# A change to a kernel

A Trainium2 kernel in raw Bass for eight cores. Each change is traced through the code before it is run; then its result is given, and at the end why.

## The inputs

From the reference program:

~~~python
kernel_name = 'mk_adaln_ffn_d4_seqx_r8_904e47'
~~~

The reference program's inputs, by name, type and shape, before any split over the cores:

~~~text
x: float32 [128, 32, 512]
cond_128: float32 [128, 128]
fside_S_0: float32 [32]
L0_cond_W0: float32 [128, 128]
L0_cond_b0: float32 [128]
L0_cond_W1: float32 [128, 128]
L0_cond_b1: float32 [128]
L0_cond_W2: float32 [128, 8]
L0_cond_b2: float32 [8]
L0_cond_weight: float32 [8, 32, 32, 1]
L0_cond_bias_k: float32 [8, 32]
L0_ffn_W: float32 [512, 512]
L0_ffn_bias: float32 [512]
L0_ffn_A: float32 [16, 16, 512]
L0_ffn_Bf: float32 [16, 512, 16]
L0_ffn_coeffs: float32 [16]
L0_ffn_scales: float32 [16]
L1_cond_weight: float32 [32, 8, 9]
L1_cond_c_weight: float32 [32, 128]
L1_ffn_router_w: float32 [4, 512]
L1_ffn_A: float32 [4, 16, 512]
L1_ffn_B: float32 [4, 512, 16]
L2_cond_W0: float32 [128, 128]
L2_cond_b0: float32 [128]
L2_cond_W1: float32 [128, 128]
L2_cond_b1: float32 [128]
L2_cond_W2: float32 [128, 8]
L2_cond_b2: float32 [8]
L2_cond_weight: float32 [8, 32, 32, 1]
L2_cond_bias_k: float32 [8, 32]
L2_ffn_weight: float32 [512, 512]
L2_ffn_bias: float32 [512]
L2_ffn_lora_A: float32 [3, 16, 512]
L2_ffn_lora_B: float32 [3, 512, 16]
L2_ffn_lora_start_indices: int32 [4]
L3_cond_weight: float32 [32, 8, 9]
L3_cond_c_weight: float32 [32, 128]
L3_ffn_inter_w: float32 [512, 2048]
L3_ffn_inter_b: float32 [2048]
L3_ffn_output_w: float32 [2048, 512]
L3_ffn_output_b: float32 [512]
~~~

## The kernel

This version passes the check below. Parts that the changes do not touch are left out, as marked.

~~~python
from contextlib import ExitStack
import numpy as np
import concourse.bass as bass
from concourse import mybir
F32 = mybir.dt.float32
F32R = mybir.dt.float32r
I32 = mybir.dt.int32
ALU = mybir.AluOpType
ACT = mybir.ActivationFunctionType
AXX = mybir.AxisListType.X
CORES = 8
P = 128
B_ALL, C, D = 128, 32, 512
B = B_ALL // CORES
ROWS = B * C
NB = P // C
T = B // NB
S = D // P
HALVES = 2
HR = ROWS // HALVES
HT = T // HALVES
# ... lines 22 to 26 left out
SHIFTS = 3
MK = 8
COND = 128
E0, R = 16, 16
ER = E0 * R // P
# ... lines 32 to 34 left out
R2 = E2 * R
# ... lines 36 to 41 left out
W0, W2 = 0, 1
PIECES = 2 + 2 * GROUPS
RAW_SLOTS, SPLIT_SLOTS, HID_SLOTS = 2, 4, 3
# ... lines 45 to 48 left out
def columns(*fields):
    at, n = {}, 0
    for name, width in fields:
        at[name] = slice(n, n + width)
        n += width
    return at, n
FIRST, FIRST_W = columns(
# ... lines 56 to 72 stand in the diff
    def __init__(self, eng, sem):
        self.eng, self.sem, self.n = eng, sem, 0
    def __call__(self, instruction):
        self.n += 1
        instruction.then_inc(self.sem, 1)
        self.eng.wait_ge(self.sem, self.n)
def program(nc, a, out):
    with ExitStack() as ctx:
        def sb(name, shape, dt=F32):
            return ctx.enter_context(nc.sbuf_tensor(name, shape, dt))
        def sem(name):
            return ctx.enter_context(nc.semaphore(name))
        def hi_lo(name, shape):
            return {part: sb(f"{name}_{part}", shape, F32R) for part in ("hi", "lo")}
        psum = ctx.enter_context(nc.psum_tensor("psum", [P, 8, 512], F32))
        first = sb("first_pack", [P, FIRST_W])
        mixp = sb("mix_pack", [P, MIXP_W])
        later = sb("later_pack", [P, LATER_W])
        lora = sb("lora_pack", [P, LORA_W])
        bands = sb("bands", [P, BANDS_W])
        ids = sb("ids", [R2, IDS_W], I32)
        merge = sb("merge_pack", [P, MERGE_W])
# ... lines 95 to 98 left out
        ones_r = sb("ones", [P, P], F32R)
# ... lines 100 to 103 left out
        att_tiles = sb("att_in_tile", [B, T, 2, MK])
        att = sb("att", [P, T, 2, MK])
# ... lines 106 to 113 left out
        mix = {n: sb(f"mix{n}", [P, T, P]) for n in (0, 2)}
        spread2 = sb("aggb_spread2", [R2, ROWS])
        ctxb = sb("context_bias", [P, 2, B])
        rows_all = sb("rows", [P, T * WIDE2])
        rows = rows_all[:, 0:T * D].rearrange("p (t d) -> p t d", t=T)
        z = rows_all[:].rearrange("p (t d) -> p t d", t=T)
        res = sb("residual", [P, B, S, C])
        act2 = hi_lo("turned", [P, S * ROWS])
        win = hi_lo("windows", [P, B, P + 2])
        raw = sb("piece_raw", [P, RAW_SLOTS, S, D])
        piece_all = {part: [sb(f"piece_{part}{n}", [P, S * (WIDE2 if n == W2 else D)], F32R)
# ... lines 125 to 133 stand in the diff
        gt = sb("above", [P, T, E1, E1])
        rank_of = sb("rank_of", [P, T, E1])
        top, den = sb("top_logit", [P, T]), sb("gate_sum", [P, T])
        gate = sb("gate", [P, T, E1])
# ... lines 138 to 144 stand in the diff
        count = sb("starts_passed", [R2, B])
# ... lines 146 to 154 stand in the diff
        att_placed, conv_turned = sem("att_placed"), sem("conv_turned")
        spread_done, z0_done, mixed0 = sem("spread_done"), sem("z0_done"), sem("mixed0")
        turned, convolved = sem("turned"), sem("convolved")
# ... lines 158 to 173 stand in the diff
        conv_based, gate_shifted, gated_done = sem("conv_based"), sem("gate_shifted"), sem("gated_done")
        att_ready, bias_split = sem("att_ready"), sem("bias_split")
# ... lines 176 to 183 stand in the diff
        rank_out = [merge[:, MERGE[f"Bf{e}"]] for e in range(ER)]
        scale = merge[:, MERGE["coef"]]
        condT = first[:, FIRST["condT"]]
        small_bands = bands[:], {k: v[:].rearrange("p n d f -> p (n d f)") for k, v in band.items()}
        small_loras = lora[:], {k: v[:] for k, v in low2.items()}
        small_a2 = (later[:, LATER["A2"]].rearrange("p (s f) -> p s f", s=S), {k: v[:, :, D:] for k, v in w2.items()})
        BANDS, A2S, LORAS = 1, 2, 3
        def bank_pair(h):
            return psum[:, 4 + 2 * h:6 + 2 * h, :].rearrange("p k (s r) -> p (k s) r", s=S // 2)
# ... lines 193 to 206 left out
        def midT_ps(h):
            return psum[0:R2, (7, 0)[h], 0:HR]
        def res_half(h):
            return res[:, h * HB:(h + 1) * HB].rearrange("p b s c -> p s b c")
        def input_part(v, k, h):
            return v[:].rearrange("p (s b c) -> p s b c", s=S, c=C)[:, 2 * k:2 * k + 2, h * HB:(h + 1) * HB]
        def by_batch(v):
            return v.rearrange("p (b c) -> p b c", c=C)
        def piece_part(part, n, q):
            return w2[part][:, q, 0:D] if n == W2 else piece[part][n % SPLIT_SLOTS][:, q]
        def half(h):
            return slice(h * HR, (h + 1) * HR)
        def tile(q):
            return slice(q * P, (q + 1) * P)
# ... lines 221 to 238 left out
        def _(sp):
            def load(name, dst):
                sp.dma_start(dst, a[name]).then_inc(loaded[name], 16)
# ... lines 242 to 244 left out
            def load_first(part):
                sp.dma_start(first[:, FIRST_PARTS[part]], a["first"][:, FIRST_PARTS[part]])\
                    .then_inc(loaded[part], 16)
            def load_merge(name):
                part = MERGE_PARTS[name]
                sp.dma_start(merge[:, part], a["merge"][:, part]).then_inc(loaded[name], 16)
            def load_x(h):
# ... lines 252 to 277 stand in the diff
            load_piece(down_piece(0))
            for n in range(4, PIECES):
                sp.wait_ge(piece_split, n - 2)
                load_piece(n)
            for s in range(S - 1):
                sp.wait_ge(out_done, s + 1)
                sp.dma_start(out[:, s], rows[:, s]).then_inc(out_stored, 16)
            for h in range(HALVES):
                sp.wait_ge(out_done, S + h)
                sp.dma_start(out[:, S - 1, half(h)], rows[:, S - 1, half(h)]).then_inc(out_stored, 16)
            sp.wait_ge(out_stored, 16 * (S + 1))
        @block.gpsimd
        def _(pool):
            link = Links(pool, pool_chain)
            nc.gpsimd.memset(ones, 1.0).then_inc(filled, 1)
            for part in ("hi", "lo"):
                for end in (0, P + 1):
# ... lines 295 to 306 stand in the diff
                    .then_inc(small_split, 1)
            def piece_low(n):
                for q in range(S):
                    pool.wait_ge(piece_hi, S * (n - 1) + q + 1)
                    part = {k: piece_part(k, n, q) for k in piece}
                    last = nc.gpsimd.tensor_tensor(part["lo"], raw[:, n % RAW_SLOTS, q], part["hi"].bitcast(F32),
# ... lines 313 to 319 stand in the diff
            pool.wait_ge(agg2_ready, 1)
            mixing_matrix(nc.gpsimd, 2)
            pool.wait_ge(bias_split, 1)
            bias_diagonal(nc.gpsimd, "hi").then_inc(diag_hi, 1)
            bias_diagonal(nc.gpsimd, "lo").then_inc(diag_lo, 1)
# ... lines 325 to 328 left out
            nc_sum(a2_sum[:], a2_sum[:], a2[:, 3], ALU.add).then_inc(a2_summed, 1)
            pool.wait_ge(x2_lo, 2 * HALVES)
# ... lines 331 to 333 left out
        def _(pe):
            def product(dst, lhsT, rhs, start=True, stop=True):
                return nc.tensor.matmul(dst, lhsT, rhs, start=start, stop=stop)
            TERMS = (("hi", "hi"), ("lo", "hi"), ("hi", "lo"))
            def turned_in(v, h):
                return {k: x[:].rearrange("p (s r) -> p s r", s=S)[:, :, half(h)] for k, x in v.items()}
# ... lines 340 to 343 left out
            def do_attention():
                pe.wait_ge(h_gelu, 2)
                for s, layer in enumerate((0, 2)):
                    last = product(psum[0:B, 2, s * MK:(s + 1) * MK], h1[:, s, :], first[:, FIRST[f"W2_{layer}"]])
                last.then_inc(att_done, 1)
# ... lines 349 to 414 stand in the diff
                    last = nc.tensor.transpose(win_ps(b // NB)[:, b % NB, :], res[:, b].rearrange("p s c -> p (s c)"),
                                               ident)
                    if b % NB == NB - 1:
                        last.then_inc(turned, 1)
            def do_conv(layer, q, terms=(0, 1, 2)):
                for n in terms:
                    i, j = TERMS[n]
                    pe.wait_ge(win_lo if j == "lo" else win_hi, T * layer + q + 1)
# ... lines 423 to 425 left out
                if 2 in terms:
                    last.then_inc(convolved, 1)
            def do_back(layer, q):
                pe.wait_ge(conv_based, T * layer + q + 1)
                for b in range(NB):
# ... lines 431 to 462 stand in the diff
            do_back(0, 0)
            do_conv(0, 2, (0, 1))
            do_back(0, 1)
            do_conv(0, 2, (2,))
            def do_feat(h):
                pe.wait_ge(conv_kept, HT * (h + 1))
# ... lines 469 to 531 left out
            pe.wait_ge(small_split, A2S)
# ... lines 533 to 535 left out
            pe.wait_ge(feat_kept, HALVES)
            do_z(1, (0,))
            do_delta(1)
# ... lines 539 to 555 stand in the diff
            do_adapters(1)
            do_conv(1, 0)
            do_turn(1, x3_done)
# ... lines 559 to 605 left out
                do_down(FK - 1, s).then_inc(summed, 1)
        @block.scalar
# ... lines 608 to 618 stand in the diff
                                                bias=first[:, FIRST[f"b{n}_{layer}"]])
                last.then_inc(h_gelu, 1)
# ... lines 621 to 652 stand in the diff
            act.wait_ge(bias_split, 1)
            for part, ready in (("hi", diag_hi), ("lo", diag_lo)):
                for t in range(T):
# ... lines 656 to 668 stand in the diff
                    act.wait_ge(down_done if n % 2 else up_done, FG * ((n - SPLIT_SLOTS - 2) // 2 + 1))
                for q in range(S):
                    nc.scalar.copy(piece_part("hi", n, q), raw[:, n % RAW_SLOTS, q]).then_inc(piece_hi, 1)
            def keep_conv(q):
                act.wait_ge(conv_turned, q + 1)
# ... lines 674 to 683 stand in the diff
                keep_win(0, q)
            small_high("lora", *small_loras)
# ... lines 686 to 709 left out
            def keep_z(t):
                act.wait_ge(z_done, t + 1)
                nc.scalar.copy(z[:, t, :].rearrange("p (i f) -> p i f", i=2), z_ps(t)).then_inc(z_kept, 1)
            def split_midT(h):
                act.wait_ge(midT_masked, h + 1)
                nc.scalar.copy(midS[0:R2, half(h)], midT[:, half(h)]).then_inc(midT_hi, 1)
            act.wait_ge(filled, 6)
# ... lines 717 to 719 left out
            split_x2(1)
# ... lines 721 to 727 stand in the diff
            piece_high(up_piece(0))
# ... lines 729 to 731 left out
            def conv3_high(q):
                act.wait_ge(conv_turned, T + q + 1)
                nc.scalar.copy(act2["hi"][:].rearrange("p (j r) -> p j r", j=S)[:, :, tile(q)]
                               .rearrange("p j (b o) -> p b j o", o=C), back_ps(q)).then_inc(conv3_hi, 1)
# ... lines 736 to 740 left out
            for f in range(FK):
# ... lines 742 to 744 left out
                nc.scalar.activation(hidden[:, f % 2], up_ps(f), ACT.Gelu_apprx_tanh,
                                     bias=later[:, LATER["interb"]][:, f:f + 1]).then_inc(gelu, 1)
# ... lines 747 to 749 left out
                nc.scalar.copy(hid["hi"][:, f % HID_SLOTS], hidden[:, f % 2]).then_inc(hid_hi, 1)
# ... lines 751 to 753 left out
        def _(dve):
# ... lines 755 to 773 stand in the diff
                    .unsqueeze(1).to_broadcast([P, T, 2, MK]), att[:], ALU.mult))
                link(nc.vector.tensor_reduce(aggb[:], bk_prod[:], AXX, ALU.add))
                link(nc.vector.tensor_copy(aggb_part["hi"][:], aggb[:]))
# ... lines 777 to 798 stand in the diff
                first[0:B, FIRST["b2"]].rearrange("p (n k) -> p n k", n=2), ALU.add))
# ... lines 800 to 807 stand in the diff
            link(nc.vector.tensor_tensor(att16[:], att16[:], att_sum[:].unsqueeze(2).to_broadcast([B, 2, MK]),
                                         ALU.mult))
            nc.vector.tensor_tensor(
# ... lines 811 to 835 stand in the diff
            for n in range(4):
                start = idf[:, IDS["starts"]][:, n:n + 1]
# ... lines 838 to 858 stand in the diff
                                        win["hi"][:, quad(q), 1:P + 1].bitcast(F32), ALU.subtract)\
                    .then_inc(win_lo, 1)
            def add_context(layer, q):
# ... lines 862 to 864 left out
                nc.vector.tensor_tensor(conv_pre[:, q % 2], conv_ps(q),
# ... lines 866 to 878 stand in the diff
            add_context(0, 0)
            dve.wait_ge(prod2_ready, 1)
            nc.vector.tensor_reduce(agg[:], prod, AXX, ALU.add).then_inc(agg2_ready, 1)
# ... lines 882 to 914 left out
            def x2(h):
# ... lines 916 to 919 left out
                for k in range(2):
# ... lines 921 to 923 left out
                    nc.vector.tensor_tensor(part["lo"], res_half(h)[:, 2 * k:2 * k + 2], part["hi"].bitcast(F32),
                                            ALU.subtract).then_inc(x2_lo, 1)
# ... lines 926 to 931 left out
            x2(1)
# ... lines 933 to 939 stand in the diff
                                        chosen[:, h * HB:(h + 1) * HB].unsqueeze(2).to_broadcast([R2, HB, C]),
                                        ALU.mult).then_inc(midT_masked, 1)
            def split_mid(h):
                dve.wait_ge(midT_hi, h + 1)
                nc.vector.tensor_tensor(midS[P // 2:P // 2 + R2, half(h)], midT[:, half(h)],
                                        midS[0:R2, half(h)].bitcast(F32), ALU.subtract).then_inc(midT_lo, 1)
# ... lines 946 to 965 stand in the diff
            x3(1)
# ... lines 967 to 974 left out
                nc.vector.tensor_tensor(part["lo"], back_ps(q), part["hi"].bitcast(F32), ALU.subtract)\
# ... lines 976 to 984 left out
                nc.vector.tensor_tensor(hid["lo"][:, slot], hidden[:, f % 2], hid["hi"][:, slot].bitcast(F32),
                                        ALU.subtract).then_inc(hid_lo, 1)
# ... lines 987 to 998 left out
def shared_inputs(i):
# ... lines 1000 to 1004 left out
        for layer in (0, 2):
            f[f"b{n}_{layer}"] = i[f"L{layer}_cond_b{n}"].reshape(P, 1)
    f["b2"] = np.tile(np.concatenate([i["L0_cond_b2"], i["L2_cond_b2"]]), (P, 1))
    part = np.arange(P)
    f["cw1"], f["cw3"] = (np.tile(i[f"L{n}_cond_c_weight"].T, (1, S)) for n in (1, 3))
    f["fside"] = np.tile(i["fside_S_0"], S).reshape(P, 1)
# ... lines 1011 to 1026 left out
    later = {"bias0": i["L0_ffn_bias"].reshape(P, S), "bias2": i["L2_ffn_bias"].reshape(P, S),
# ... lines 1028 to 1035 left out
    bands = np.zeros((S, C, 2, SHIFTS, S, C), np.float32)
    for n, layer in enumerate((1, 3)):
# ... lines 1038 to 1050 left out
    pieces = [turned_weight(i["L0_ffn_W"]), turned_weight(i["L2_ffn_weight"])]
    for n in range(GROUPS):
        pieces += [up[n], down[n]]
    def pack(fields, at, rows=P):
# ... lines 1055 to 1058 left out
def core_inputs(i, shared, core):
    own = slice(core * B, (core + 1) * B)
    x = by_position(i["x"][own])
    f, at = shared["first"]
    fields = dict(f, condT=i["cond_128"][own].T)
    ids = np.concatenate([shared["starts"], np.arange(core * B, (core + 1) * B, dtype=np.int32)])
# ... lines 1065 to 1070 stand in the diff
    from concourse.bacc import Bacc
    from concourse.bass_utils import run_bass_kernel_spmd
    i = {n: np.asarray(v) for n, v in inputs.items()}
    shared = shared_inputs(i)
    maps = [{f"in_{n}": v for n, v in core_inputs(i, shared, core).items()} for core in range(CORES)]
# ... lines 1076 to 1080 left out
    got = run_bass_kernel_spmd(nc, maps, core_ids=list(range(CORES)))
    turned = [got.results[core]["out"].reshape(P, S, B, C) for core in range(CORES)]
    return np.concatenate([y.transpose(2, 3, 0, 1).reshape(B, C, D) for y in turned])
~~~

## The check

Each version is built for the chip and then run in the instruction-level simulator with its race detector on. The run must end, and the outputs must be finite and agree with the reference within bounds. A version can fail by a data race, a semaphore race, a deadlock, NaN or inf, wrong values, a read of memory that it has not written, or a refusal by the build. The simulator fills memory that was never written with NaN and refuses most reads of bytes that still belong to an earlier tile.

## Change 1, to the kernel above

~~~diff
--- before.py
+++ after.py
@@ -56,17 +56,17 @@
     ("condT", B), ("W0_0", P), ("W0_2", P), ("b0_0", 1), ("b0_2", 1), ("W1_0", P), ("W1_2", P), ("b1_0", 1),
     ("b1_2", 1), ("W2_0", MK), ("W2_2", MK), ("b2", 2 * MK), ("in_tile", T), ("place", P), ("cw1", P), ("cw3", P),
     ("fside", 1))
-FIRST_PARTS = {"first": slice(0, FIRST["W1_0"].start), "second": slice(FIRST["W1_0"].start, FIRST["cw1"].start),
-               "third": slice(FIRST["cw1"].start, FIRST_W)}
-MIXP, MIXP_W = columns(("mask", NB), ("bk0", MK), ("bk2", MK), ("wk0", C * MK), ("wk2", C * MK), ("ident", P),
+FIRST_PARTS = {"first": slice(0, FIRST["cw1"].start), "third": slice(FIRST["cw1"].start, FIRST_W)}
+MIXP, MIXP_W = columns(("mask", NB), ("bk0", MK), ("bk2", MK), ("wk0", C * MK), ("ident", P), ("wk2", C * MK),
                        ("adapter", 1), ("lower", E1 * E1))
+MIXP_PARTS = {"mix_a": slice(0, MIXP["wk2"].start), "mix_b": slice(MIXP["wk2"].start, MIXP_W)}
 MERGE, MERGE_W = columns(("coef", ER), ("scal", ER), ("Bf0", D), ("A0", D), ("Bf1", D), ("A1", D))
 MERGE_PARTS = {"merge0": slice(0, MERGE["A0"].stop), "merge1": slice(MERGE["Bf1"].start, MERGE_W)}
 LATER, LATER_W = columns(("bias0", S), ("bias2", S), ("outb", S), ("interb", FK), ("A1", S * NF1), ("A2", S * R2))
 LORA, LORA_W = columns(("B1", D), ("B2", D))
 BANDS_W = 2 * SHIFTS * P
 WIDE2 = D + R2
-WARM = 11
+WARM = 10
 SUM_W = 16
 IDS, IDS_W = columns(("starts", 4), ("batch", B))
 class Links:
@@ -125,9 +125,6 @@
                             for n in range(SPLIT_SLOTS)] for part in ("hi", "lo")}
         piece = {part: [t[:, 0:PIECE].rearrange("p (s f) -> p s f", s=S) for t in tiles]
                  for part, tiles in piece_all.items()}
-        low_rank = {part: {"A": tiles[-1][:, 0:ER * D].rearrange("p (e d) -> p e d", e=ER),
-                           "Bf": tiles[-1][:, ER * D:2 * ER * D].rearrange("p (e d) -> p e d", e=ER)}
-                    for part, tiles in piece_all.items()}
         w2 = {part: tiles[W2][:].rearrange("p (s f) -> p s f", s=S) for part, tiles in piece_all.items()}
         feat = sb("features", [P, T, NF1])
         ge = sb("not_below", [P, T, E1, E1])
@@ -138,7 +135,7 @@
         gated = sb("gated", [P, T, E1, R])
         gatedT = sb("gatedT", [P, ROWS], F32R)
         w_sum, a2_sum = sb("chunks_summed", [P, D]), sb("a2_summed", [P, R2])
-        sums = {n: sb(f"weight_sums{n}", [P, S + 1]) for n in (0, 2)}
+        sums = sb("weight_sums", [P, S + 1])
         midT = conv_pre[0:R2, 1].rearrange("p b m -> p (b m)")
         midS = sb("midT_split", [P, ROWS], F32R)
         idf = sb("ids_float", [R2, IDS_W])
@@ -146,9 +143,9 @@
         chosen = sb("adapter_chosen", [R2, B])
         hid = {part: sb(f"hidden_{part}", [P, HID_SLOTS, ROWS], F32R) for part in ("hi", "lo")}
         diag = {n: {part: t[:, n // 2] for part, t in hid.items()} for n in (0, 2)}
-        loaded = {n: sem(f"{n}_loaded") for n in ("first", "second", "third", "mixp", "merge0", "merge1",
+        loaded = {n: sem(f"{n}_loaded") for n in ("first", "third", "mix_a", "mix_b", "merge0", "merge1", "xr",
                                                   "x0", "x1", "later", "lora", "bands", "ids")}
-        w0_loaded = [sem(f"w0_loaded{q}") for q in range(S)]
+        w0_loaded = [sem(f"w0_loaded{n}") for n in range(2)]
         piece_loaded = [sem(f"piece_loaded{n}") for n in range(RAW_SLOTS)]
         out_stored = sem("out_stored")
         h_done, ctx_done, att_done, merged = sem("h_done"), sem("ctx_done"), sem("att_done"), sem("merged")
@@ -158,16 +155,16 @@
         feat_done, sums_done, gated_turned = sem("feat_done"), sem("sums_done"), sem("gated_turned")
         delta, z_done, mid_mixed = sem("delta"), sem("z_done"), sem("mid_mixed")
         mixed2, up_done, down_done, summed = sem("mixed2"), sem("up_done"), sem("down_done"), sem("out_summed")
-        a_hi, h_gelu, att_exp, spread_kept = sem("a_hi"), sem("h_gelu"), sem("att_exp"), sem("spread_kept")
+        h_gelu, att_exp, spread_kept = sem("h_gelu"), sem("att_exp"), sem("spread_kept")
         agg2_ready, prod2_ready, bias_added = sem("agg2_ready"), sem("prod2_ready"), sem("bias_added")
         w2_summed, a2_summed = sem("w2_summed"), sem("a2_summed")
-        w0_hi, x_hi, z0_kept, win_hi = sem("w0_hi"), sem("x_hi"), sem("z0_kept"), sem("win_hi")
+        w0_hi, x_hi, win_hi = sem("w0_hi"), sem("x_hi"), sem("win_hi")
         gate_exp, gatedT_hi, sums_kept = sem("gate_exp"), sem("gatedT_hi"), sem("sums_kept")
         x2_hi, z_kept, midT_hi = sem("x2_hi"), sem("z_kept"), sem("midT_hi")
         conv_kept, feat_kept, conv3_hi = sem("conv_kept"), sem("feat_kept"), sem("conv3_hi")
         gelu, hid_hi = sem("gelu"), sem("hid_hi")
         piece_hi, small_hi = sem("piece_hi"), sem("small_hi")
-        bf_hi, bf_lo, x_lo = sem("bf_hi"), sem("bf_lo"), sem("x_lo")
+        bf_scaled, x_lo = sem("bf_scaled"), sem("x_lo")
         ctx_kept, att_kept, att_shifted = sem("ctx_kept"), sem("att_kept"), sem("att_shifted")
         mix_ready, diag_hi, diag_lo = sem("mix_ready"), sem("bias_diagonal_hi"), sem("bias_diagonal_lo")
         w0_added, x1_done, win_lo = sem("w0_added"), sem("x1_done"), sem("win_lo")
@@ -176,8 +173,8 @@
         gatedT_lo, x2_done, x2_lo = sem("gatedT_lo"), sem("x2_done"), sem("x2_lo")
         midT_masked, midT_lo, x3_done = sem("midT_masked"), sem("midT_lo"), sem("x3_done")
         conv3_lo, hid_lo, out_done, chain = sem("conv3_lo"), sem("hid_lo"), sem("out_done"), sem("vector_chain")
-        filled, a_lo, w0_lo = sem("filled"), sem("a_lo"), sem("w0_lo")
-        small_split, w_summed, pool_chain = sem("small_split"), sem("w_summed"), sem("gpsimd_chain")
+        filled, w0_lo = sem("filled"), sem("w0_lo")
+        small_split, pool_chain = sem("small_split"), sem("gpsimd_chain")
         piece_split = sem("piece_split")
         ident = mixp[:, MIXP["ident"]]
         rank_in = [merge[:, MERGE[f"A{e}"]] for e in range(ER)]
@@ -252,26 +249,29 @@
                 x = a["xT"][:, h * S * HR:(h + 1) * S * HR]
                 sp.dma_start(res[:, h * HB:(h + 1) * HB].rearrange("p b s c -> p (b s c)"), x)\
                     .then_inc(loaded[f"x{h}"], 16)
-            def load_w0(q):
-                sp.dma_start(raw[:, W0, q], a["pieces"][W0][:, q * D:(q + 1) * D]).then_inc(w0_loaded[q], 16)
+            def load_mix(name):
+                part = MIXP_PARTS[name]
+                sp.dma_start(mixp[:, part], a["mixp"][:, part]).then_inc(loaded[name], 16)
+            def load_w0(n):
+                sp.dma_start(raw[:, W0, 2 * n:2 * n + 2].rearrange("p s f -> p (s f)"),
+                             a["pieces"][W0][:, 2 * n * D:2 * (n + 1) * D]).then_inc(w0_loaded[n], 16)
+            load_first("first")
             load_merge("merge0")
-            load_first("first")
-            load_first("second")
             load_merge("merge1")
-            load_x(0)
-            load_w0(0)
-            load_x(1)
-            for q in range(1, S):
-                load_w0(q)
-            load("mixp", mixp[:])
+            load_mix("mix_a")
+            load("xr", rows_all[:, 0:T * D])
+            for n in range(2):
+                load_w0(n)
+            for h in range(HALVES):
+                load_x(h)
+            load("bands", bands[:])
             load_first("third")
-            load("ids", ids[:])
             load("later", later[:])
-            load("bands", bands[:])
+            load_mix("mix_b")
             load_piece(W2)
             load("lora", lora[:])
+            load("ids", ids[:])
             sp.wait_ge(w0_lo, S)
-            sp.wait_ge(w_summed, 1)
             load_piece(up_piece(0))
             sp.wait_ge(piece_split, W2)
             sp.wait_ge(w2_summed, 1)
@@ -295,12 +295,6 @@
                     nc.gpsimd.memset(win[part][:, :, end:end + 1].bitcast(F32), 0.0).then_inc(filled, 1)
             nc.gpsimd.memset(midS[:].bitcast(F32), 0.0).then_inc(filled, 1)
             nc_sum = nc.gpsimd.tensor_tensor
-            pool.wait_ge(w0_added, 2)
-            link(nc_sum(w_sum[:], raw[:, W0, 0], raw[:, W0, 1], ALU.add))
-            pool.wait_ge(w0_added, 3)
-            link(nc_sum(w_sum[:], w_sum[:], raw[:, W0, 2], ALU.add))
-            pool.wait_ge(w0_added, 4)
-            nc_sum(w_sum[:], w_sum[:], raw[:, W0, 3], ALU.add).then_inc(w_summed, 1)
             def small_low(n, src, parts):
                 pool.wait_ge(small_hi, n)
                 nc.gpsimd.tensor_tensor(parts["lo"], src, parts["hi"].bitcast(F32), ALU.subtract)\
@@ -313,7 +307,9 @@
                                                    ALU.subtract)
                 last.then_inc(piece_split, 1)
             pool.wait_ge(mix_ready, 1)
+            pool.wait_ge(w0_lo, S)
             small_low(BANDS, *small_bands)
+            pool.wait_ge(loaded["mix_b"], 16)
             mixing_products(nc.gpsimd, 1, 2).then_inc(prod2_ready, 1)
             piece_low(W2)
             small_low(A2S, *small_a2)
@@ -349,66 +345,56 @@
             def keep_warm(n):
                 for _ in range(n):
                     product(psum[:, 7, 0:P], ones, ones)
-            def merge_term(e, n):
-                u, v = TERMS[n]
-                pe.wait_ge(a_lo if u == "lo" else a_hi, e + 1)
-                pe.wait_ge(bf_lo if v == "lo" else bf_hi, e + 1)
+            def merge_rank(e):
+                pe.wait_ge(bf_scaled, e + 1)
                 for q in range(S):
-                    last = product(psum[:, 4 + q, :], low_rank[u]["A"][:, e, q * P:(q + 1) * P],
-                                   low_rank[v]["Bf"][:, e, :], e == 0 and n == 0, e == ER - 1 and n == 2)
-                    if e == ER - 1 and n == 2:
+                    last = product(psum[:, 4 + q, :], rank_in[e][:, tile(q)], rank_out[e], e == 0, e == ER - 1)
+                    if e == ER - 1:
                         last.then_inc(merged, 1)
-            def spread_bias(layer, bank):
+            def spread_bias(layer, bank, alone):
                 pe.wait_ge(diag_hi, layer // 2 + 1)
                 product(psum[:, bank, :], ones_r[:], diag[layer]["hi"], True, False)
                 pe.wait_ge(diag_lo, layer // 2 + 1)
-                product(psum[:, bank, :], ones_r[:], diag[layer]["lo"], False, True)\
-                    .then_inc(spread_done, 1)
-            def do_sums(layer, bank):
-                if layer == 2:
-                    pe.wait_ge(w2_summed, 1)
-                    pe.wait_ge(a2_summed, 1)
-                else:
-                    pe.wait_ge(w_summed, 1)
-                for s in range(S + layer // 2):
+                return product(psum[:, bank, :], ones_r[:], diag[layer]["lo"], False, alone)
+            def do_sums(bank):
+                pe.wait_ge(w2_summed, 1)
+                pe.wait_ge(a2_summed, 1)
+                for s in range(S + 1):
                     w = w_sum[:, s * P:(s + 1) * P] if s < S else a2_sum[:]
                     last = product(psum[0:w.shape[1], bank, s * SUM_W:(s + 1) * SUM_W], w, ones[:, 0:SUM_W])
                 last.then_inc(sums_done, 1)
             pe.wait_ge(filled, 1)
             keep_warm(WARM)
-            for n in range(3):
-                merge_term(0, n)
             pe.wait_ge(loaded["first"], 16)
             hidden_layer(0, lambda s: condT)
-            merge_term(1, 0)
-            pe.wait_ge(loaded["second"], 16)
+            keep_warm(2)
             pe.wait_ge(h_gelu, 1)
             hidden_layer(1, lambda s: h0[:, s, :])
-            merge_term(1, 1)
+            keep_warm(2)
             do_attention()
-            merge_term(1, 2)
-            def do_z0(k, tiles):
-                for terms in ((0, 2), (1,)):
-                    for t in tiles:
-                        x = turned_in(act2, t // HT)
-                        for n in terms:
-                            i, j = TERMS[n]
-                            pe.wait_ge(w0_lo if i == "lo" else w0_hi, k + 1)
-                            pe.wait_ge(x_lo if j == "lo" else x_hi, 2 * (t // HT) + k // 2 + 1)
-                            last = product(psum[:, t, :], x[j][:, k, t % HT * P:(t % HT + 1) * P],
-                                           piece[i][W0][:, k], k == 0 and n == 0, k == S - 1 and n == 1)
-                        if k == S - 1 and n == 1:
-                            last.then_inc(z0_done, 1)
-            def do_mix0(h):
-                pe.wait_ge(z0_kept, HT * (h + 1))
-                if h:
-                    pe.wait_ge(bias_added, HALVES)
+            pe.wait_ge(loaded["merge0"], 16)
+            merge_rank(0)
+            pe.wait_ge(att_ready, 1)
+            product(psum[:, 3, 0:T * 2 * MK], first[0:B, FIRST["place"]],
+                    att_tiles[:].rearrange("p t n k -> p (t n k)")).then_inc(att_placed, 1)
+            pe.wait_ge(loaded["merge1"], 16)
+            merge_rank(1)
+            def do_mix0(s):
+                for t in range(T):
+                    last = product(psum[:, s, tile(t)], rows[:, t, tile(s)], mix[0][:, t, :], False, t == T - 1)
+                last.then_inc(mixed0, 1)
+            def do_z0(h, k, n):
+                i, j = TERMS[n]
+                pe.wait_ge(w0_lo if i == "lo" else w0_hi, k + 1)
+                pe.wait_ge(x_lo if j == "lo" else x_hi, k + 1)
                 for s in range(S):
-                    for t in range(HT):
-                        last = product(bank_pair(h)[:, s, t * P:(t + 1) * P],
-                                       rows[:, HT * h + t, s * P:(s + 1) * P], mix[0][:, HT * h + t, :])
-                    if s % 2:
-                        last.then_inc(mixed0, 1)
+                    if h == 0 and k == 0 and n == 0:
+                        pe.wait_ge(w0_added, s + 1)
+                    last = product(psum[:, 4 + s, half(h)], piece[i][W0][:, k, tile(s)],
+                                   act2[j][:, k * ROWS + h * HR:k * ROWS + (h + 1) * HR],
+                                   k == 0 and n == 0, k == S - 1 and n == 2)
+                    if k == S - 1 and n == 2:
+                        last.then_inc(z0_done, 1)
             def do_turn(h, ready):
                 pe.wait_ge(ready, S * (h + 1))
                 for b in range(h * HB, (h + 1) * HB):
@@ -431,32 +417,30 @@
                     last = nc.tensor.transpose(back_ps(q)[:, b].rearrange("p j o -> p (j o)"),
                                                conv_pre[:, q % 2, b], ident)
                 last.then_inc(conv_turned, 1)
-            do_z0(0, range(HT))
-            pe.wait_ge(att_shifted, 1)
-            do_z0(0, range(HT, T))
-            do_z0(1, range(T))
-            pe.wait_ge(att_ready, 1)
-            pe.wait_ge(w0_added, 2)
-            product(psum[:, 4, 0:T * 2 * MK], first[0:B, FIRST["place"]],
-                    att_tiles[:].rearrange("p t n k -> p (t n k)")).then_inc(att_placed, 1)
-            do_z0(2, range(T))
+            pe.wait_ge(att_kept, 1)
+            for s in range(S):
+                spread_bias(0, s, False)
+            pe.wait_ge(mix_ready, 1)
+            pe.wait_ge(loaded["xr"], 16)
+            for s in range(S):
+                do_mix0(s)
+            for k in range(S):
+                for n in range(3):
+                    do_z0(0, k, n)
+            pe.wait_ge(x_lo, S)
             pe.wait_ge(loaded["third"], 16)
             for s in range(2):
-                last = product(psum[:, 5, s * B:(s + 1) * B], first[:, FIRST[("cw1", "cw3")[s]]], condT)
+                last = product(psum[:, 0, s * B:(s + 1) * B], first[:, FIRST[("cw1", "cw3")[s]]], condT)
             last.then_inc(ctx_done, 1)
-            pe.wait_ge(w0_added, S)
-            spread_bias(0, 6)
-            do_sums(0, 7)
-            do_z0(3, range(T))
-            pe.wait_ge(mix_ready, 1)
-            pe.wait_ge(ctx_kept, 1)
-            do_mix0(0)
-            pe.wait_ge(sums_kept, 1)
-            do_mix0(1)
+            for k in range(S):
+                for n in range(3):
+                    do_z0(1, k, n)
             do_turn(0, x1_done)
             pe.wait_ge(small_split, BANDS)
             pe.wait_ge(filled, 5)
+            pe.wait_ge(x1_done, S + 1)
             do_conv(0, 0, (0, 1))
+            pe.wait_ge(ctx_kept, 1)
             do_turn(1, x1_done)
             do_conv(0, 0, (2,))
             do_conv(0, 1)
@@ -539,17 +523,17 @@
             do_z(1, (1,))
             do_z(2)
             pe.wait_ge(x2_done, 2 * S)
-            spread_bias(2, 6)
-            do_sums(2, 4)
+            spread_bias(2, 6, True).then_inc(spread_done, 1)
+            do_sums(4)
             pe.wait_ge(mix_ready, 2)
             do_mid_mix(0)
             do_z(3)
-            pe.wait_ge(sums_kept, 2)
+            pe.wait_ge(sums_kept, 1)
             do_mix2(0, range(S - 1))
             do_mid_mix(1)
             do_mix2(0, range(S - 1, S))
             do_adapters(0)
-            pe.wait_ge(bias_added, 2 * HALVES)
+            pe.wait_ge(bias_added, HALVES)
             pe.wait_ge(spread_kept, 1)
             do_mix2(1, range(S))
             do_turn(0, x3_done)
@@ -608,11 +592,8 @@
         def _(act):
             act.wait_ge(filled, 1)
             nc.scalar.activation(scratch[:, 0:1], ones[:, 0:1], ACT.Gelu)
-            for e in range(ER):
-                act.wait_ge(loaded[f"merge{e}"], 16)
-                nc.scalar.copy(low_rank["hi"]["A"][:, e, :], rank_in[e]).then_inc(a_hi, 1)
             def gelu_layer(n):
-                act.wait_ge(loaded[("first", "second")[n]], 16)
+                act.wait_ge(loaded["first"], 16)
                 act.wait_ge(h_done, n + 1)
                 for s, layer in enumerate((0, 2)):
                     last = nc.scalar.activation((h0, h1)[n][:, s, :], psum[:, n, s * B:(s + 1) * B], ACT.Gelu,
@@ -621,32 +602,22 @@
             def w0_high(q):
                 act.wait_ge(w0_added, q + 1)
                 nc.scalar.copy(piece["hi"][W0][:, q], raw[:, W0, q]).then_inc(w0_hi, 1)
-            def x_high(k, h):
-                act.wait_ge(loaded[f"x{h}"], 16)
-                nc.scalar.copy(input_part(act2["hi"], k, h), res_half(h)[:, 2 * k:2 * k + 2]).then_inc(x_hi, 1)
+            def x_high(s):
+                act.wait_ge(mixed0, s + 1)
+                nc.scalar.copy(act2["hi"][:, s * ROWS:(s + 1) * ROWS], psum[:, s, :]).then_inc(x_hi, 1)
             gelu_layer(0)
             gelu_layer(1)
             nc.scalar.activation(scratch[:, 0:1], ones[:, 0:1], ACT.Exp)
-            x_high(0, 0)
-            x_high(1, 0)
-            w0_high(0)
             act.wait_ge(att_shifted, 1)
             nc.scalar.activation(att16[:], att16[:], ACT.Exp).then_inc(att_exp, 1)
-            x_high(0, 1)
-            w0_high(1)
-            x_high(1, 1)
-            w0_high(2)
-            w0_high(3)
             def keep_spread2(bank):
-                act.wait_ge(spread_done, 2)
+                act.wait_ge(spread_done, 1)
                 nc.scalar.copy(spread2[:], psum[0:R2, bank, :]).then_inc(spread_kept, 1)
-            def keep_sums(layer, bank):
-                act.wait_ge(sums_done, layer // 2 + 1)
-                kept = nc.scalar.copy(sums[layer][:, 0:S], psum[:, bank, 0:S * SUM_W]
-                                      .rearrange("p (s f) -> p s f", s=S)[:, :, 0])
-                if layer == 2:
-                    kept = nc.scalar.copy(sums[layer][0:R2, S:S + 1], psum[0:R2, bank, S * SUM_W:S * SUM_W + 1])
-                kept.then_inc(sums_kept, 1)
+            def keep_sums(bank):
+                act.wait_ge(sums_done, 1)
+                nc.scalar.copy(sums[:, 0:S], psum[:, bank, 0:S * SUM_W].rearrange("p (s f) -> p s f", s=S)[:, :, 0])
+                nc.scalar.copy(sums[0:R2, S:S + 1], psum[0:R2, bank, S * SUM_W:S * SUM_W + 1])\
+                    .then_inc(sums_kept, 1)
             def small_high(name, src, parts):
                 act.wait_ge(loaded[name], 16)
                 nc.scalar.copy(parts["hi"], src).then_inc(small_hi, 1)
@@ -656,13 +627,21 @@
                     last = nc.scalar.activation(diag[0][part][:, t * P:(t + 1) * P], ident, ACT.Copy,
                                                 scale=aggb_part[part][:, t, 0:1].bitcast(F32))
                 last.then_inc(ready, 1)
+            w0_high(0)
+            x_high(0)
+            w0_high(1)
+            x_high(1)
+            w0_high(2)
+            x_high(2)
+            x_high(3)
+            w0_high(3)
             def keep_win(layer, q):
                 act.wait_ge(turned, T * layer + q + 1)
                 nc.scalar.copy(win["hi"][:, quad(q), 1:P + 1], win_ps(q)).then_inc(win_hi, 1)
             def piece_high(n):
                 act.wait_ge(piece_loaded[n % RAW_SLOTS], 16 * ((n + 1) // RAW_SLOTS))
                 if n == W0 + SPLIT_SLOTS:
-                    act.wait_ge(z0_done, T)
+                    act.wait_ge(z0_done, HALVES * S)
                 elif n == W2 + SPLIT_SLOTS:
                     act.wait_ge(z_done, T)
                 elif n > W2 + SPLIT_SLOTS:
@@ -674,10 +653,6 @@
                 nc.scalar.copy(conv[:, :, tile(q)].rearrange("p j (b o) -> p b j o", o=C), back_ps(q))\
                     .then_inc(conv_kept, 1)
             small_high("bands", *small_bands)
-            keep_sums(0, 7)
-            for t in range(T):
-                act.wait_ge(z0_done, t + 1)
-                nc.scalar.copy(rows[:, t], psum[:, t, :]).then_inc(z0_kept, 1)
             piece_high(W2)
             small_high("later", *small_a2)
             for q in range(T):
@@ -721,7 +696,7 @@
             keep_z(1)
             keep_z(2)
             keep_spread2(6)
-            keep_sums(2, 4)
+            keep_sums(4)
             split_midT(0)
             keep_z(3)
             split_midT(1)
@@ -755,19 +730,11 @@
             link = Links(dve, chain)
             dve.wait_ge(loaded["merge0"], 16)
             link(nc.vector.tensor_tensor(scale, scale, merge[:, MERGE["scal"]], ALU.mult))
-            def split_merge(e):
+            def scale_rank(e):
                 dve.wait_ge(loaded[f"merge{e}"], 16)
-                nc.vector.tensor_scalar(low_rank["hi"]["Bf"][:, e], rank_out[e], scale[:, e:e + 1], None,
-                                        ALU.mult).then_inc(bf_hi, 1)
-                dve.wait_ge(a_hi, e + 1)
-                nc.vector.tensor_tensor(low_rank["lo"]["A"][:, e, :], rank_in[e],
-                                        low_rank["hi"]["A"][:, e, :].bitcast(F32), ALU.subtract).then_inc(a_lo, 1)
-                dve.wait_ge(bf_hi, e + 1)
-                nc.vector.scalar_tensor_tensor(out=low_rank["lo"]["Bf"][:, e], in0=rank_out[e],
-                                               scalar=scale[:, e:e + 1], in1=low_rank["hi"]["Bf"][:, e].bitcast(F32),
-                                               op0=ALU.mult, op1=ALU.subtract).then_inc(bf_lo, 1)
-            split_merge(0)
-            split_merge(1)
+                nc.vector.tensor_scalar(rank_out[e], rank_out[e], scale[:, e:e + 1], None, ALU.mult)\
+                    .then_inc(bf_scaled, 1)
+            scale_rank(0)
             def mixed_biases():
                 link(nc.vector.tensor_tensor(
                     bk_prod[:], mixp[:, MIXP["bk0"].start:MIXP["bk2"].stop].rearrange("p (n k) -> p n k", n=2)
@@ -777,22 +744,19 @@
                 nc.vector.tensor_tensor(aggb_part["lo"][:], aggb[:], aggb_part["hi"][:].bitcast(F32),
                                         ALU.subtract).then_inc(bias_split, 1)
             def add_low_rank(q):
-                dve.wait_ge(w0_loaded[q], 16)
+                dve.wait_ge(w0_loaded[q // 2], 16)
                 dve.wait_ge(merged, q + 1)
                 nc.vector.tensor_tensor(raw[:, W0, q], psum[:, 4 + q, :], raw[:, W0, q], ALU.add).then_inc(w0_added, 1)
             def weight_low(q):
                 dve.wait_ge(w0_hi, q + 1)
                 nc.vector.tensor_tensor(piece["lo"][W0][:, q], raw[:, W0, q], piece["hi"][W0][:, q].bitcast(F32),
                                         ALU.subtract).then_inc(w0_lo, 1)
-            def x_low(k, h):
-                dve.wait_ge(x_hi, 2 * h + k + 1)
-                nc.vector.tensor_tensor(input_part(act2["lo"], k, h), res_half(h)[:, 2 * k:2 * k + 2],
-                                        input_part(act2["hi"], k, h).bitcast(F32), ALU.subtract).then_inc(x_lo, 1)
-            x_low(0, 0)
-            add_low_rank(0)
-            x_low(1, 0)
-            weight_low(0)
-            dve.wait_ge(loaded["second"], 16)
+            def x_low(s):
+                dve.wait_ge(x_hi, s + 1)
+                part = slice(s * ROWS, (s + 1) * ROWS)
+                nc.vector.tensor_tensor(act2["lo"][:, part], psum[:, s, :], act2["hi"][:, part].bitcast(F32),
+                                        ALU.subtract).then_inc(x_lo, 1)
+            dve.wait_ge(loaded["first"], 16)
             dve.wait_ge(att_done, 1)
             link(nc.vector.tensor_tensor(
                 att16[:], psum[0:B, 2, 0:2 * MK].rearrange("p (n k) -> p n k", n=2),
@@ -800,8 +764,7 @@
             link(nc.vector.tensor_reduce(att_top[:], att16[:], AXX, ALU.max))
             nc.vector.tensor_tensor(att16[:], att16[:], att_top[:].unsqueeze(2).to_broadcast([B, 2, MK]),
                                     ALU.subtract).then_inc(att_shifted, 1)
-            x_low(0, 1)
-            add_low_rank(1)
+            scale_rank(1)
             dve.wait_ge(att_exp, 1)
             link(nc.vector.tensor_reduce(att_sum[:], att16[:], AXX, ALU.add))
             link(nc.vector.reciprocal(att_sum[:], att_sum[:]))
@@ -811,25 +774,24 @@
                 att_tiles[:], att16[:].unsqueeze(1).to_broadcast([B, T, 2, MK]),
                 first[0:B, FIRST["in_tile"]].unsqueeze(2).unsqueeze(3).to_broadcast([B, T, 2, MK]), ALU.mult)\
                 .then_inc(att_ready, 1)
-            weight_low(1)
-            x_low(1, 1)
-            add_low_rank(2)
-            weight_low(2)
-            add_low_rank(3)
-            weight_low(3)
             dve.wait_ge(att_placed, 1)
-            nc.vector.tensor_copy(att[:], psum[:, 4, 0:T * 2 * MK].rearrange("p (t n k) -> p t n k", t=T, n=2))\
+            nc.vector.tensor_copy(att[:], psum[:, 3, 0:T * 2 * MK].rearrange("p (t n k) -> p t n k", t=T, n=2))\
                 .then_inc(att_kept, 1)
-            dve.wait_ge(loaded["mixp"], 16)
+            dve.wait_ge(loaded["mix_a"], 16)
             dve.wait_ge(att_kept, 1)
             mixed_biases()
             link(mixing_products(nc.vector, 0, 0))
             link(nc.vector.tensor_reduce(agg[:], prod, AXX, ALU.add))
             mixing_matrix(nc.vector, 0)
-            dve.wait_ge(loaded["third"], 16)
-            dve.wait_ge(ctx_done, 1)
-            nc.vector.tensor_scalar(ctxb[:], psum[:, 5, 0:2 * B].rearrange("p (n b) -> p n b", n=2),
-                                    first[:, FIRST["fside"]], None, ALU.add).then_inc(ctx_kept, 1)
+            for q in range(S):
+                add_low_rank(q)
+            for q in range(2):
+                x_low(q)
+                weight_low(q)
+            x_low(2)
+            weight_low(2)
+            x_low(3)
+            weight_low(3)
             dve.wait_ge(loaded["ids"], 16)
             link(nc.vector.tensor_copy(idf[:], ids[:]))
             batch = idf[:, IDS["batch"]]
@@ -838,21 +800,25 @@
                 link(nc.vector.tensor_scalar(count[:], batch, start, None, ALU.is_ge) if n == 0 else
                      nc.vector.scalar_tensor_tensor(out=count[:], in0=batch, scalar=start, in1=count[:],
                                                     op0=ALU.is_ge, op1=ALU.add))
+            dve.wait_ge(loaded["mix_b"], 16)
             link(nc.vector.tensor_scalar(chosen[:], count[:], mixp[0:R2, MIXP["adapter"]], None, ALU.is_equal))
-            def add_mixed_bias(layer, h):
+            dve.wait_ge(ctx_done, 1)
+            nc.vector.tensor_scalar(ctxb[:], psum[:, 0, 0:2 * B].rearrange("p (n b) -> p n b", n=2),
+                                    first[:, FIRST["fside"]], None, ALU.add).then_inc(ctx_kept, 1)
+            def add_mixed_bias(h):
                 for s in range(S):
                     last = nc.vector.scalar_tensor_tensor(
                         out=res_half(h)[:, s], in0=by_batch(psum[:, 6, half(h)]),
-                        scalar=sums[layer][:, s:s + 1], in1=res_half(h)[:, s], op0=ALU.mult, op1=ALU.add)
+                        scalar=sums[:, s:s + 1], in1=res_half(h)[:, s], op0=ALU.mult, op1=ALU.add)
                 last.then_inc(bias_added, 1)
-            def residual(h, s, bias, done):
-                nc.vector.scalar_tensor_tensor(out=res_half(h)[:, s], in0=by_batch(bank_pair(h)[:, s, :]),
-                                               scalar=later[:, LATER[bias]][:, s:s + 1], in1=res_half(h)[:, s],
-                                               op0=ALU.add, op1=ALU.add).then_inc(done, 1)
-            def x1(h, chunks):
-                for s in chunks:
-                    dve.wait_ge(mixed0, 2 * h + s // 2 + 1)
-                    residual(h, s, "bias0", x1_done)
+            def residual(h, s, src, bias, done):
+                nc.vector.scalar_tensor_tensor(out=res_half(h)[:, s], in0=by_batch(src), scalar=later[:, LATER[bias]][:, s:s + 1],
+                                               in1=res_half(h)[:, s], op0=ALU.add, op1=ALU.add).then_inc(done, 1)
+            def x1(h):
+                dve.wait_ge(loaded[f"x{h}"], 16)
+                for s in range(S):
+                    dve.wait_ge(z0_done, S * h + s + 1)
+                    residual(h, s, psum[:, 4 + s, half(h)], "bias0", x1_done)
             def split_win(layer, q):
                 dve.wait_ge(win_hi, T * layer + q + 1)
                 nc.vector.tensor_tensor(win["lo"][:, quad(q), 1:P + 1], win_ps(q),
@@ -866,13 +832,8 @@
                                         ctxb[:, layer, quad(q)].unsqueeze(2).to_broadcast([P, NB, P]), ALU.add)\
                     .then_inc(conv_based, 1)
             dve.wait_ge(loaded["later"], 16)
-            dve.wait_ge(sums_kept, 1)
-            dve.wait_ge(spread_done, 1)
-            add_mixed_bias(0, 0)
-            add_mixed_bias(0, 1)
-            dve.wait_ge(bias_added, HALVES)
-            x1(0, range(S))
-            x1(1, range(S))
+            x1(0)
+            x1(1)
             dve.wait_ge(filled, 5)
             for q in range(T):
                 split_win(0, q)
@@ -933,7 +894,7 @@
             def mask_mid(h):
                 dve.wait_ge(mid_mixed, h + 1)
                 link(nc.vector.scalar_tensor_tensor(out=midT[:, half(h)], in0=spread2[:, half(h)],
-                                                    scalar=sums[2][0:R2, S:S + 1], in1=midT_ps(h), op0=ALU.mult,
+                                                    scalar=sums[0:R2, S:S + 1], in1=midT_ps(h), op0=ALU.mult,
                                                     op1=ALU.add))
                 nc.vector.tensor_tensor(midT[:, half(h)].rearrange("p (b o) -> p b o", o=C),
                                         midT[:, half(h)].rearrange("p (b o) -> p b o", o=C),
@@ -946,20 +907,19 @@
             def x3(h):
                 for s in range(S):
                     dve.wait_ge(mixed2, 2 * h + s // 2 + 1)
-                    residual(h, s, "bias2", x3_done)
+                    residual(h, s, bank_pair(h)[:, s, :], "bias2", x3_done)
             dve.wait_ge(piece_loaded[W2], 16)
-            dve.wait_ge(sums_done, 1)
             nc.vector.tensor_reduce(w_sum[:], raw[:, W2].rearrange("p s f -> p f s"), AXX, ALU.add)\
                 .then_inc(w2_summed, 1)
-            dve.wait_ge(sums_kept, 2)
-            dve.wait_ge(spread_done, 2)
-            add_mixed_bias(2, 0)
-            add_mixed_bias(2, 1)
+            dve.wait_ge(sums_kept, 1)
+            dve.wait_ge(spread_done, 1)
+            add_mixed_bias(0)
+            add_mixed_bias(1)
             dve.wait_ge(spread_kept, 1)
             mask_mid(0)
             split_mid(0)
             mask_mid(1)
-            dve.wait_ge(bias_added, 2 * HALVES)
+            dve.wait_ge(bias_added, HALVES)
             x3(0)
             split_mid(1)
             split_win(1, 0)
@@ -1065,6 +1025,7 @@
     got = {n: v for n, v in shared.items() if n not in ("first", "starts")}
     got["first"] = np.concatenate([np.asarray(fields[name]).reshape(P, -1) for name in at], axis=1)
     got["ids"] = np.tile(ids.astype(np.int32), (R2, 1))
+    got["xr"] = x.reshape(T, NB, C, P, S).transpose(1, 2, 0, 4, 3).reshape(P, T * D)
     got["xT"] = x.transpose(2, 0, 3, 1).reshape(P, S * ROWS)
     return {n: np.ascontiguousarray(v) for n, v in got.items()}
 def kernel(**inputs):
~~~

### Trace

1. Hunks in order.
- Constants: `FIRST_PARTS` loses "second". `MIXP` is reordered and split into `mix_a` and `mix_b`. `WARM` becomes 10.
- Buffers: `low_rank` is removed and `sums` becomes one tile.
- Semaphores: `loaded` gains `mix_a`, `mix_b` and `xr`, and `w0_loaded` shrinks to two. `bf_scaled` replaces the split pairs. `z0_kept` and `w_summed` go.
- SP: new load order, with `xr` loaded into `rows_all`.
- Pool: the weight sum is removed, and waits on `w0_lo` and `mix_b` are added.
- PE: the merge runs in plain F32. `spread_bias` and `do_mix0` fill banks 0 to 3. `do_z0(h, k, n)` fills banks 4 to 7, one column half per `h`. The ctx product moves to bank 0.
- ACT: `x_high(s)` reads bank s, and `keep_sums` runs once.
- DVE: `scale_rank`, `x_low` from PSUM, `x1` from `psum[:, 4 + s, half(h)]`, and recounted waits.
- Host: adds `got["xr"]`.

2. Host layout. Does `xr` match its use? `xT` is `x.transpose(2, 0, 3, 1)` into [P, B, S, C], so x is (B, C, P, S). `reshape(T, NB, C, P, S).transpose(1, 2, 0, 4, 3)` gives (NB, C, T, S, P): 128 partitions, and 4 tiles of 512 columns. `rows[:, t, tile(s)]` is then chunk s of the rows of tile t. `load("xr", ...)` writes those bytes and PE waits `loaded["xr"]`. Closed.

3. Pack splits. `mixed_biases` slices `bk0` to `bk2`, which are still adjacent and lie in `mix_a`, as do `mask`, `wk0` and `ident`. DVE waits `mix_a`, and ACT reads `ident` after `bias_split`, which follows that wait. Pool waits `mix_b` before the layer 2 products, and DVE waits it before `adapter`. The body of `mixing_products` is left out; its slices cannot be checked.

4. Merge. `scale_rank(e)` waits `loaded[f"merge{e}"]`, scales `rank_out[e]` in place and increments `bf_scaled`. The product into `scale` is linked before it. PE waits `loaded["merge0"]`, then `bf_scaled` at 1, later `merge1` and 2. Both operands are F32. Banks 4 to 7 start at e=0 and stop at e=1. `keep_warm` uses bank 7 only before `merge_rank(0)`, on the same in-order matmul queue. Closed.

5. Can banks 0 to 3 be taken over safely? Banks 0 and 1 are read by the gelu layers, and `do_attention` waits `h_gelu` at 2. Banks 2 and 3 are read by DVE before `att_kept`, on which PE waits. `spread_bias(0, s, False)` starts each bank and adds the low half. `do_mix0(s)` then adds four 128-column products with start False, so bits set over 512 columns make them accumulate, as the Trainium skill's PSUM page states. `mixed0` rises once per finished bank. ACT reads bank s, then DVE reads it after `x_hi`; PE writes bank s+1 meanwhile. The ctx product in bank 0 waits `x_lo` at S=4. Closed.

6. Deadlock around the bias? ACT builds `diag[0]` after `bias_split`, which DVE produces before `mixing_matrix`. PE waits `diag_hi` 1 and `diag_lo` 1, then `mix_ready`. DVE runs `add_low_rank` 0 to 3 after `mixing_matrix`; `merged` reaches 4 before PE waits `att_kept`. ACT runs `w0_high(0)`, `x_high(0)` and so on; DVE runs `x_low(0)`, `weight_low(0)` and onward in a compatible order. Pool's second `diag_hi` needs `agg2_ready`, which DVE reaches after `x1`, hence after PE passed the first count. No cycle and no ambiguous count. `spread_done` and `sums_done` now fire once, and their waits were lowered to 1. Closed.

7. Raw slot 0. `load_piece(up_piece(0))` now waits only `w0_lo` at 4. The Pool reader is gone; `weight_low(q)` waits `w0_hi`, so ACT's read is also finished. Closed.

8. `do_z0` for h=0. For k=0, n=0, s=0..3, `pe.wait_ge(w0_added, s + 1)` guards the DVE read of bank 4+s. The start flag is at (0,0), the stop flag at (3,2), and `z0_done` rises 1..4 as banks 4..7 get half 0, columns 0 to 255.

9. What happens in the same banks next? PE waits `x_lo`, `third`, issues the two ctx products (`ctx_done`), then `do_z0(1, k, n)`. Its first write is `psum[:, 4, 256:512]`, then banks 5, 6, 7, and this repeats for 12 (k, n) pairs, 48 matmuls in all. The waits inside are `w0_lo`, `w0_hi`, `x_lo` and `x_hi`, all already met. The guard `w0_added` applies only for `h == 0`. Nothing there waits `x1_done`.

10. What does DVE do then? It waits `ctx_done`, writes `ctxb`, waits `later`, and enters `x1(0)`: `dve.wait_ge(z0_done, S * h + s + 1)`, values 1 to 4, all met by the h=0 pass. It reads `psum[:, 4 + s, 0:256]` on all 128 partitions. So `ctx_done` releases DVE at about the moment PE begins the second half, and PE's 48 matmuls run through banks 4 to 7 during these four reads.

11. Is this a byte overlap? No: columns 0 to 255 against 256 to 511. The start flag of h=1 clears bits over the bank but not data, so half 0 values survive. Are disjoint columns enough? The Trainium skill's PSUM page says a TensorE write and a VectorE read in one bank and quadrant at the same time collide even at disjoint columns, and that guarding must be by bank. Here both touch all four quadrants of bank 4+s.

12. Could some other wait separate them? `z0_done` orders the read after the h=0 writes only. The next PE wait on `x1_done` is in `do_turn(0, x1_done)`, after all of `do_z0(1, ...)`. The added `pe.wait_ge(x1_done, S + 1)` stands later still. No edge runs from `x1(0)` to the h=1 matmuls, nor from their end to `x1(0)`. By contrast, the removed `do_mix0` used `bank_pair(h)`, a separate pair for each half, and signalled once per whole bank. The suspicion stands.

13. Remaining places. `x1(1)` waits `z0_done` 5 to 8, after each bank's last write. `residual` and `x_low` each have one PSUM input and write SBUF, which is legal. The banks of `win_ps` and `conv_ps` are left out.

14. Forecast. The values would come out right by dataflow, and no hang or missing write appears. The fault is the unordered sharing of banks 4 to 7 between `do_z0(1, ...)` and `x1(0)`, a PSUM bank conflict that the schedule makes nearly certain to overlap. The remaining doubt is whether the check judges by bank or only by bytes.

Verdict before the run: it fails with a data race (chance of passing: 27 in 100).

### Result

The version failed with a data race.

~~~text
PsumBankConflict: PSUM bank conflict (core 0): DVE READ(psum) and the earlier PE WRITE(psum) both use PSUM bank 4, partitions 0-31, and nothing orders them: the earlier instruction is PE instruction #120 and engine DVE is only synchronized with PE instructions through #103.
Prior Instruction I-378 :  PE Matmult wait:S[x_hi]>=2 out=[dt.float32@psum_set+2304:[[4096, 128], [1, 256]]] in=[dt.float32r@turned_hi_set+768:[[2048, 128], [1, 256]], dt.float32r@piece_lo0_set+512:[[2048, 128], [1, 128]]] start_tensor_calc=False stop_tensor_calc=False tile_size=(128, 128) tile_position=(0, 0) 
Current Instruction I-1699 : DVE TensorScalarPtr wait:S[z0_done]>=1 out=[dt.float32@residual_set:[[2048, 128], [128, 8], [1, 32]]] in=[dt.float32@psum_set+2048:[[4096, 128], [1, 256]], dt.float32@later_pack_set:[[492, 128], [1, 1]], dt.float32@residual_set:[[2048, 128], [128, 8], [1, 32]]] op0=AluOpType.add reverse0=False op1=AluOpType.add reverse1=False apply_transpose=False is_tensor_scalar_addr=False is_scalar_tensor_tensor=True is_tensor_tensor_scan=False negate_second_output=False  update:S[x1_done]++1
~~~

## Trying a fix

Steps 9 to 12 of the trace found this fault. I-1699 is `x1(0)` reading bank 4 at byte 2048 after `z0_done` 1. I-378 is `do_z0(1, 1, 0)`, s=0, writing at byte 2304 as PE #120; DVE is synchronized only through #103. The guard needs a counterpart for h=1.

~~~diff
--- before.py
+++ after.py
@@ -389,6 +389,6 @@
                 pe.wait_ge(x_lo if j == "lo" else x_hi, k + 1)
                 for s in range(S):
-                    if h == 0 and k == 0 and n == 0:
-                        pe.wait_ge(w0_added, s + 1)
+                    if k == 0 and n == 0:
+                        pe.wait_ge(x1_done if h else w0_added, s + 1)
                     last = product(psum[:, 4 + s, half(h)], piece[i][W0][:, k, tile(s)],
                                    act2[j][:, k * ROWS + h * HR:k * ROWS + (h + 1) * HR],
~~~

The first h=1 write to bank 4+s now follows the h=0 read of that bank, for all four banks, and `x1(1)` already waits for each bank's last write. `x1(0)` needs only `ctx_done`, the h=0 counts and loads, all issued before the new wait, so no cycle is seen. Counts 1 to 4 on `x1_done` come from DVE in order. The risk left is a hidden conflict in the left-out banks of `win_ps` or `conv_ps`. Chance of passing: 85 in 100.

The patched version passed the check.

The run confirms that the new wait removes the reported conflict and builds no deadlock; the patched version was not run on a chip. It cures the fault by ordering each bank's half 0 read before its half 1 writes. The cause's "at byte 2048" and "at byte 2304" are false: the offsets count F32 elements. Its "`do_z0(1, 1, 0)`" is false too: I-378 reads `piece_lo0_set` and `turned_hi_set`, the term `("lo", "hi")`, so it is `do_z0(1, 1, 1)` with s=0. It gives up writing half 1 of a bank before `x1(0)` has read that bank. Waiting for `z0_done` at `S + s + 1` in `x1(0)` instead is untested.

## Why change 1 failed

The rule that decides the case is in the message and in the Trainium skill's PSUM page: two engines whose accesses to one bank and quadrant may fall at the same time conflict, even at disjoint columns. The wait on `z0_done` orders the read after half 0 alone, and nothing orders it against half 1.

Before the change, `do_mix0` wrote each half into its own banks through `bank_pair(h)`, and `mixed0` rose once per finished bank.

A run on a chip could go wrong: overlapping accesses raise `PSUM_COLLISION`, and colliding reads mostly return wrong data. That was not run.

The trace in hindsight. Steps 9 to 12 decided it, and they hold apart from the timing in step 10. The result settles the doubt in step 14: the check judges by bank, not by bytes. Steps 10 and 14 guess at timing ("at about the moment", "nearly certain to overlap"); the message shows only missing order. Steps 3 and 13 leave the body of `mixing_products` and the banks of `win_ps` and `conv_ps` open, since those lines are left out. The patched version passed, so no second fault was hidden behind the first in this check.

To carry over. When a change splits one PSUM bank between two column halves, check that the engine evacuating the first half is ordered against the matmuls of the second. Disjoint columns do not separate them where both touch the same partition quadrant. A wait for the read before the second half's first write to each bank does, and so does placing each half in its own banks.
